# Three-layer graph convolution, then eight-head adjacency-weighted attention, with residual normalisation

A Trainium2 kernel in raw Bass, and a series of changes to it. Each change is traced through the code, then its result is given.

The kernel pipelines graphs: iteration b computes attention for graph b in 32 slots while 26 numbered jobs build the next graph's convolution, projections and values in three PSUM banks (`job_ps`), and x is split for the graph after that. The tensor engine runs `scores`, `turn`, `context`, the jobs and `out_product`; the scalar engine runs exponentials and copies, the vector engine masking, splits, reciprocals and normalisation, GpSimd the shifts and powers, and the sync engine the DMAs. The operands of the job and score matmuls are split into high and low F32R parts whose products are summed. After the set-up, hand-overs are semaphores whose wait values `due` computes from the graph number and a count inside the graph. The Trainium skill's page "PSUM — Partial Sum Buffer" states that ScalarE, VectorE and GpSimdE queues are strict FIFO and that matmuls complete in program order, so a count names all earlier work of its engine.

## The inputs

The reference program's inputs, by name, type and shape:

~~~text
x: float32 [16, 512, 256]
adj: float32 [16, 512, 512]
L0_gnn_W1: float32 [256, 256]
L0_gnn_b1: float32 [256]
L0_gnn_W2: float32 [256, 256]
L0_gnn_b2: float32 [256]
L0_gnn_W3: float32 [256, 256]
L0_gnn_b3: float32 [256]
L1_gnn_Wq: float32 [256, 256]
L1_gnn_bq: float32 [256]
L1_gnn_Wk: float32 [256, 256]
L1_gnn_bk: float32 [256]
L1_gnn_Wv: float32 [256, 256]
L1_gnn_bv: float32 [256]
L1_gnn_Wo: float32 [256, 256]
L1_gnn_bo: float32 [256]
~~~

## The kernel

This version passes the check below.

~~~python
from contextlib import ExitStack
import numpy as np
import concourse.bass as bass
from concourse import mybir
F32 = mybir.dt.float32
F32R = mybir.dt.float32r
ALU = mybir.AluOpType
ACT = mybir.ActivationFunctionType
P = 128
HEADS = 8
EPS = 1e-5
ADJ_T, AX, H1, S2, H2, S3, OUT3, X_T, K0, Q0, V, K1, Q1 = 0, 4, 6, 8, 10, 12, 14, 18, 20, 21, 22, 24, 25
JOBS = 26
JOB_BANKS = 3
BANK = [j % JOB_BANKS for j in range(JOBS)]
PARTS = [2 if j in (AX, AX + 1, H2, H2 + 1) else 1 for j in range(JOBS)]
PLAN = {
    0: [(0, 0), (1, 0)], 1: [(2, 0), (3, 0)],
    2: [(AX, 0)], 3: [(AX, 1)], 4: [(AX + 1, 0)], 6: [(AX + 1, 1)],
    7: [(H1, 0)], 8: [(H1 + 1, 0)],
    10: [(S2, 0)], 11: [(S2 + 1, 0)],
    12: [(H2, 0)], 14: [(H2, 1)], 15: [(H2 + 1, 0)], 16: [(H2 + 1, 1)],
    18: [(S3, 0)], 19: [(S3 + 1, 0)],
    20: [(OUT3, 0)], 21: [(OUT3 + 1, 0)], 22: [(OUT3 + 2, 0)], 23: [(OUT3 + 3, 0)],
    25: [(X_T, 0), (X_T + 1, 0)],
    26: [(K0, 0)], 27: [(Q0, 0)], 28: [(V, 0)], 29: [(V + 1, 0)], 30: [(K1, 0)], 31: [(Q1, 0)],
}
assert [x for i in sorted(PLAN) for x in PLAN[i]] == [(j, k) for j in range(JOBS) for k in range(PARTS[j])]
RELU_JOBS = (H1, H1 + 1, H2, H2 + 1)
VECTOR_ONLY = (*range(OUT3, X_T), V, V + 1)
SCALAR_JOBS = [j for j in range(JOBS) if j not in VECTOR_ONLY]
EXP_LAG, TRANSPOSE_LAG = 1, 4
RINV_LAG, PV_LAG, CTX_LAG, WO_LAG, Y2_LAG, STATS2_LAG, NORM2_LAG = 6, 9, 9, 10, 11, 11, 12
NORM1_LAG = 1
SPLIT_X_SLOTS, LO_OF_X_SLOTS = (9, 13), (11, 14, 17, 18)
RESIDUAL_SLOTS, X_WITH_BIAS_SLOTS = (6, 10, 12, 15), (25, 26, 27, 29)
DRAIN_SLOTS = NORM2_LAG - 3
def gcn_attention_kernel(nc, x, adj, W1, b1, W2, b2, W3, b3, Wq, bq, Wk, bk, Wv, bv, Wo, bo, out):
    B, N, F = x.shape
    NT, FC = N // P, F // P
    DH = F // HEADS
    GROUP = P // DH
    GROUPS = HEADS // GROUP
    SLOTS = HEADS * NT
    STEPS = SLOTS // GROUP
    TERMS = P // DH
    assert (NT, FC, DH, GROUP, GROUPS, TERMS) == (4, 2, 32, 4, 2, 4)
    SCORE_SCALE = 2.0 * DH ** -0.5
    STACK_DMAS = 2 * TERMS
    ACT_COPIES = 3
    x_v = x.rearrange("b (t p) f -> b p t f", p=P)
    adj_v = adj.rearrange("b (t p) m -> b p t m", p=P)
    out_v = out.rearrange("b (t p) f -> b p t f", p=P)
    with ExitStack() as ctx:
        def sb(name, shape, dt=F32):
            return ctx.enter_context(nc.sbuf_tensor(name, shape, dt))
        def sem(name):
            return ctx.enter_context(nc.semaphore(name))
        ident = sb("ident", [P, P])
        adj_in = sb("adj_in", [P, NT, N])
        mask = sb("mask", [P, NT, N])
        adjT = [sb(f"adjT_{k}", [P, NT, N], F32R) for k in "hl"]
        x_in = sb("x_in", [P, NT, F])
        xs = [sb(f"xs_{k}", [P, NT, F], F32R) for k in "hl"]
        xb = sb("xb", [P, NT, F])
        prod = [sb(f"prod_{k}", [P, NT * F], F32R) for k in "hl"]
        hid = sb("hid", [P, FC, N])
        hids = [sb(f"hids_{k}", [P, FC, N], F32R) for k in "hl"]
        y1 = sb("y1", [P, 2, 2, F])
        xn = sb("xn", [P, NT, F])
        res = sb("res", [P, NT, F])
        qk = {t: [sb(f"{t}_{k}", [P, GROUPS, N], F32R) for k in "hl"] for t in "qk"}
        stack = {t: sb(f"{t}_stack", [P, HEADS, N], F32R) for t in "qk"}
        v_new = sb("v_new", [P, NT, F])
        v_use = sb("v_use", [P, NT, F])
        masked = sb("masked", [P, 2, N])
        probs = sb("probs", [P, 4, N])
        probsT = sb("probsT", [P, 2, GROUP, N])
        ctxT = sb("ctxT", [P, GROUPS, NT, P])
        rinvT = sb("rinvT", [P, P])
        y2 = sb("y2", [P, 2, F])
        out_sb = sb("out_sb", [P, 2, F])
        w_gcn = [sb(f"w_gcn_{k}", [P, 3, FC, F], F32R) for k in "hl"]
        w_qkv = [sb(f"w_qkv_{k}", [P, 3, FC, F], F32R) for k in "hl"]
        w_o = sb("w_o", [P, FC, F])
        b_cols = sb("b_cols", [P, 4, FC])
        b_rows = sb("b_rows", [P, 3, F])
        rowmax = sb("rowmax", [P, GROUP])
        shift = sb("shift", [P, GROUP])
        rowsum = sb("rowsum", [P, 2, GROUP])
        rinv = sb("rinv", [P, 2, GROUP])
        rinv_wide = sb("rinv_wide", [P, P])
        stats1 = sb("stats1", [P, 2, 2, 6])
        mv1 = sb("mv1", [P, 2, 2, 2])
        ve1 = sb("ve1", [P, 2, 2])
        rstd1 = sb("rstd1", [P, 2, 2])
        stats2 = sb("stats2", [P, 2, 6])
        mv2 = sb("mv2", [P, 2, 2])
        ve2 = sb("ve2", [P, 2, 1])
        rstd2 = sb("rstd2", [P, 2, 1])
        minus_half = sb("minus_half", [P, 2])
        staged = probsT[:, :, :, :].rearrange("p a h n -> p (a h n)")[:, 0:7 * FC * F]\
            .rearrange("p (w c f) -> p w c f", w=7, c=FC)
        b_staged = masked[0:2 * FC, :, 0:P]
        b_by_feature = masked[0:2 * FC, 0, P:2 * P]
        def ps(name):
            return ctx.enter_context(nc.psum_tensor(name, [P, N], F32))
        score_ps = [ps("score0"), ps("score1")]
        turn_ps = [ps("turn0"), ps("turn1")]
        ctx_ps = ps("ctx_ps")
        ctx_acc, rinv_ps, wo_ps = ctx_ps[:, 0:P], ctx_ps[:, P:2 * P], ctx_ps[:, 2 * P:2 * P + F]
        job_ps = [ps(f"job{k}") for k in range(JOB_BANKS)]
        w_loaded = sem("w_loaded")
        ident_zero, ident_ready = sem("ident_zero"), sem("ident_ready")
        b_ordered = sem("b_ordered")
        w_turned, w_hi, w_ready = sem("w_turned"), sem("w_hi"), sem("w_ready")
        x_loaded, adj_loaded = sem("x_loaded"), sem("adj_loaded")
        mask_loaded = [sem(f"mask_loaded{t}") for t in range(NT)]
        stack_ready = [sem(f"stack_ready{g}") for g in range(GROUPS)]
        v_ready = [sem(f"v_ready{g}") for g in range(GROUPS)]
        out_stored = [sem(f"out_stored{k}") for k in range(2)]
        x_hi, x_lo, xb_ready, res_ready = sem("x_hi"), sem("x_lo"), sem("xb_ready"), sem("res_ready")
        job_made, job_hi, job_done = sem("job_made"), sem("job_hi"), sem("job_done")
        hid_hi = sem("hid_hi")
        stats1_ready, mv1_ready = sem("stats1_ready"), sem("mv1_ready")
        ve1_ready, rstd1_ready, xn_ready = sem("ve1_ready"), sem("rstd1_ready"), sem("xn_ready")
        scores_made, masked_ready, shift_ready = sem("scores_made"), sem("masked_ready"), sem("shift_ready")
        probs_ready, turned = sem("probs_ready"), sem("turned")
        copied_act, copied_dve = sem("copied_act"), sem("copied_dve")
        rinv_raw, rinv_ready, pv_made, rinvT_ready, ctx_ready = (
            sem("rinv_raw"), sem("rinv_ready"), sem("pv_made"), sem("rinvT_ready"), sem("ctx_ready"))
        wo_made, y2_ready, stats2_ready, mv2_ready = (
            sem("wo_made"), sem("y2_ready"), sem("stats2_ready"), sem("mv2_ready"))
        ve2_ready, rstd2_ready, out_ready = sem("ve2_ready"), sem("rstd2_ready"), sem("out_ready")
        def exists(graph):
            b, off = graph
            return not isinstance(b, int) or 0 <= b + off < B
        def due(graph, per_graph, count):
            b, off = graph
            n = b * per_graph + (off * per_graph + count)
            return None if isinstance(n, int) and n <= 0 else n
        def held(eng, value):
            return eng.to_reg(value) if value is not None and not isinstance(value, int) else value
        def ago(b, slot, lag):
            return ((b, 0), slot - lag) if slot >= lag else ((b, -1), slot - lag + SLOTS)
        def iterations(eng, iteration, last_looped):
            iteration(-1)
            iteration(0)
            with eng.Fori(1, last_looped + 1) as b:
                iteration(b)
            for b in range(last_looped + 1, B):
                iteration(b)
            iteration(B)
        def slots(b):
            return range(DRAIN_SLOTS if isinstance(b, int) and b == B else SLOTS)
        def jobs_in(slot):
            return [j for j, part in PLAN.get(slot, []) if part == PARTS[j] - 1]
        def last_in_bank(j):
            return max(k if k < j else k - JOBS for k in range(JOBS) if k != j and BANK[k] == BANK[j])
        def scalar_count(j):
            return sum(k <= j for k in SCALAR_JOBS)
        def act_copies(slot):
            return ACT_COPIES * (slot // GROUP) + min(slot % GROUP, ACT_COPIES)
        def split_target(j):
            if j < AX:
                return [t[:, j, :] for t in adjT]
            if j < H1:
                return [t[:, (j - AX) * N:(j - AX + 1) * N] for t in prod]
            if S2 <= j < H2:
                return [t[:, (j - S2) * N:(j - S2 + 1) * N] for t in prod]
            if S3 <= j < OUT3:
                return [t[:, (j - S3) * N:(j - S3 + 1) * N] for t in prod]
            if X_T <= j < K0:
                return [t[:, j - X_T, :] for t in hids]
            raise ValueError(j)
        block = ctx.enter_context(nc.Block())
        @block.sync
        def _(sp):
            for n, w in enumerate((W1, W2, W3, Wq, Wk, Wv, Wo)):
                sp.dma_start(staged[:, n, :, :], w.rearrange("(c p) f -> p c f", p=P)).then_inc(w_loaded, 16)
            sp.dma_start(x_in[:], x_v[0]).then_inc(x_loaded, 16)
            sp.dma_start(adj_in[:], adj_v[0]).then_inc(adj_loaded, 16)
            for n, v in enumerate((b1, b2, bq, bk)):
                sp.dma_start(b_staged[FC * (n % 2):FC * (n % 2 + 1), n // 2, :], v.rearrange("(c p) -> c p", p=P)).then_inc(w_loaded, 16)
            for n, v in enumerate((b3, bv, bo)):
                sp.dma_start(b_rows[:, n, :], v.partition_broadcast(P)).then_inc(w_loaded, 16)
            def load_adj(b):
                if exists((b, 2)):
                    n = held(sp, due((b, 1), JOBS, ADJ_T + NT))
                    sp.wait_ge(ident_ready, 1)
                    sp.wait_ge(job_made, n)
                    sp.dma_start(adj_in[:], adj_v[b + 2]).then_inc(adj_loaded, 16)
            def load_x(b):
                if exists((b, 3)):
                    for used in (x_lo, xb_ready):
                        n = held(sp, due((b, 2), NT, NT))
                        sp.wait_ge(ident_ready, 1)
                        sp.wait_ge(used, n)
                    sp.dma_start(x_in[:], x_v[b + 3]).then_inc(x_loaded, 16)
            def load_mask(b, t):
                if exists((b, 1)):
                    if (n := held(sp, due((b, 0), SLOTS, SLOTS - (NT - 1 - t) * GROUP))) is not None:
                        sp.wait_ge(ident_ready, 1)
                        sp.wait_ge(masked_ready, n)
                    sp.dma_start(mask[:, t, :], adj_v[b + 1, :, t, :]).then_inc(mask_loaded[t], 16)
            def stack_group(b, g, t):
                if exists((b, 1)):
                    n = held(sp, due((b, 1), JOBS, {"k": (K0, K1), "q": (Q0, Q1)}[t][g] + 1))
                    sp.wait_ge(ident_ready, 1)
                    sp.wait_ge(job_done, n)
                    if (n := held(sp, due((b, 0), SLOTS, SLOTS // GROUPS * (g + 1)))) is not None:
                        sp.wait_ge(ident_ready, 1)
                        sp.wait_ge(scores_made, n)
                    for term in range(TERMS):
                        part = qk[t][term % 2 if t == "q" else term // 2]
                        sp.dma_start(
                            stack[t][DH * term:DH * (term + 1), GROUP * g:GROUP * (g + 1), :].bitcast(F32),
                            part[:, g, :].bitcast(F32)).then_inc(stack_ready[g], 16)
            def copy_v(b, g):
                if exists((b, 1)):
                    n = held(sp, due((b, 1), JOBS, V + 2))
                    sp.wait_ge(ident_ready, 1)
                    sp.wait_ge(job_done, n)
                    if (n := held(sp, due((b, 0), STEPS, NT * (g + 1)))) is not None:
                        sp.wait_ge(ident_ready, 1)
                        sp.wait_ge(pv_made, n)
                    cols = slice(g * P, (g + 1) * P)
                    sp.dma_start(v_use[:, :, cols], v_new[:, :, cols]).then_inc(v_ready[g], 16)
            def store(graph, t):
                if exists(graph):
                    b, off = graph
                    n = held(sp, due(graph, NT, t + 1))
                    sp.wait_ge(ident_ready, 1)
                    sp.wait_ge(out_ready, n)
                    sp.dma_start(out_v[b + off, :, t, :], out_sb[:, t % 2, :]).then_inc(out_stored[t % 2], 16)
            def iteration(b):
                load_mask_of_previous = not isinstance(b, int) or b >= 0
                if load_mask_of_previous:
                    stack_group(b - 1, 1, "k")
                    store((b, -1), 1)
                    stack_group(b - 1, 1, "q")
                    load_mask(b - 1, NT - 1)
                    store((b, -1), 2)
                load_adj(b)
                if load_mask_of_previous:
                    copy_v(b - 1, 1)
                    store((b, -1), 3)
                if isinstance(b, int) and b == B:
                    return
                load_mask(b, 0)
                load_mask(b, 1)
                stack_group(b, 0, "k")
                stack_group(b, 0, "q")
                load_mask(b, 2)
                store((b, 0), 0)
                copy_v(b, 0)
                load_x(b)
            load_x(-2)
            iterations(sp, iteration, B - 4)
            for k in range(2):
                n = held(sp, due((B - 1, 0), 16 * NT // 2, 16 * NT // 2))
                sp.wait_ge(ident_ready, 1)
                sp.wait_ge(out_stored[k], n)
        @block.tensor
        def _(pe):
            def three(dst, lhs, rhs, chunks, part=0, parts=1, sources=None):
                for c in range(chunks // parts * part, chunks // parts * (part + 1)):
                    if sources is not None:
                        graph, of_chunk = sources
                        pe.wait_ge(job_done, due(graph, JOBS, of_chunk[c] + 1))
                    for i, j in ((0, 0), (0, 1), (1, 0)):
                        last = pe.matmul(dst, lhs(i, c), rhs(j, c), start=(c == 0 and i + j == 0),
                                         stop=(c == chunks - 1 and i == 1))
                return last
            axT_part = [t[:].rearrange("p (c n) -> p c n", c=FC) for t in prod]
            sup_part = [t[:].rearrange("p (t f) -> p t f", t=NT) for t in prod]
            pe.wait_ge(w_loaded, 16 * 14)
            pe.wait_ge(ident_ready, 1)
            for n, bank in enumerate((*job_ps, score_ps[0])):
                for e in range(FC):
                    for c in range(FC):
                        last = pe.transpose(bank[:, (FC * e + c) * P:(FC * e + c + 1) * P],
                                            staged[:, 3 + n, c, e * P:(e + 1) * P], ident[:])
                last.then_inc(w_turned, 1)
            pe.transpose(score_ps[1][:, 0:2 * FC], b_staged[:, 0, :], ident[0:2 * FC, 0:2 * FC])
            pe.wait_ge(b_ordered, 1)
            pe.transpose(score_ps[1][:, 2 * FC:4 * FC], b_by_feature,
                         ident[0:2 * FC, 0:2 * FC]).then_inc(w_turned, 1)
            def job(b, j, part):
                graph = (b, 1)
                if not exists(graph):
                    return
                bank = job_ps[BANK[j]]
                if part == 0 and (n := due(graph, JOBS, last_in_bank(j) + 1)) is not None:
                    pe.wait_ge(job_done, n)
                if j == ADJ_T:
                    pe.wait_ge(adj_loaded, due(graph, 16, 16))
                by_chunk = {AX: (0, 1, 2, 3), H1: (AX, AX + 1), S2: (H1, H1 + 1), H2: (S2, S2, S2 + 1, S2 + 1),
                            S3: (H2, H2 + 1), OUT3: (S3, S3, S3 + 1, S3 + 1), K0: (X_T, X_T + 1)}.get(j)
                sources = None if by_chunk is None else (graph, by_chunk)
                if j < AX:
                    for t in range(NT):
                        last = pe.transpose(bank[:, t * P:(t + 1) * P],
                                            adj_in[:, t, j * P:(j + 1) * P], ident[:])
                elif j < H1:
                    if j == AX and part == 0:
                        pe.wait_ge(x_hi, due(graph, 2, 2))
                        pe.wait_ge(x_lo, due(graph, NT, NT))
                    f = j - AX
                    last = three(bank[:], lambda i, m: xs[i][:, m, f * P:(f + 1) * P],
                                 lambda i, m: adjT[i][:, m, :], NT, part, PARTS[j], sources)
                elif j < S2:
                    f = j - H1
                    last = three(bank[:], lambda i, c: w_gcn[i][:, 0, c, f * P:(f + 1) * P],
                                 lambda i, c: axT_part[i][:, c, :], FC, sources=sources)
                elif j < H2 or S3 <= j < OUT3:
                    layer = 1 if j < H2 else 2
                    for t in range(2):
                        n = 2 * (j - (S2 if j < H2 else S3)) + t
                        last = three(bank[:, t * F:(t + 1) * F],
                                     lambda i, c: hids[i][:, c, n * P:(n + 1) * P],
                                     lambda i, c: w_gcn[i][:, layer, c, :], FC, sources=sources)
                elif j < S3:
                    f = j - H2
                    last = three(bank[:], lambda i, m: sup_part[i][:, m, f * P:(f + 1) * P],
                                 lambda i, m: adjT[i][:, m, :], NT, part, PARTS[j], sources)
                elif j < X_T:
                    n = j - OUT3
                    last = three(bank[:, 0:F],
                                 lambda i, m: adjT[i][:, m, n * P:(n + 1) * P],
                                 lambda i, m: sup_part[i][:, m, :], NT, sources=sources)
                elif j < K0:
                    if j == X_T:
                        pe.wait_ge(xn_ready, due(graph, NT, NT))
                    for t in range(NT):
                        last = pe.transpose(bank[:, t * P:(t + 1) * P],
                                            xn[:, t, (j - X_T) * P:(j - X_T + 1) * P], ident[:])
                elif j in (V, V + 1):
                    for t in range(2):
                        n = 2 * (j - V) + t
                        last = three(bank[:, t * F:(t + 1) * F],
                                     lambda i, c: hids[i][:, c, n * P:(n + 1) * P],
                                     lambda i, c: w_qkv[i][:, 2, c, :], FC)
                else:
                    g = 0 if j < V else 1
                    w = 0 if j in (Q0, Q1) else 1
                    last = three(bank[:], lambda i, c: w_qkv[i][:, w, c, g * P:(g + 1) * P],
                                 lambda i, c: hids[i][:, c, :], FC, sources=sources)
                if part == PARTS[j] - 1:
                    last.then_inc(job_made, 1)
            def scores(b, i):
                graph = (b, 0)
                if not exists(graph):
                    return
                step, h = divmod(i, GROUP)
                g, t = divmod(step, NT)
                if i % (SLOTS // GROUPS) == 0:
                    pe.wait_ge(stack_ready[g], due(graph, 16 * STACK_DMAS, 16 * STACK_DMAS))
                if (n := due(graph, SLOTS, i - 1)) is not None:
                    pe.wait_ge(masked_ready, n)
                head = GROUP * g + h
                pe.matmul(score_ps[i % 2][:], stack["q"][:, head, t * P:(t + 1) * P],
                          stack["k"][:, head, :], start=True, stop=True).then_inc(scores_made, 1)
            def turn(b, i):
                graph, k = ago(b, i, TRANSPOSE_LAG)
                if not exists(graph):
                    return
                pe.wait_ge(probs_ready, due(graph, SLOTS, k + 1))
                if (k - 2) % GROUP < ACT_COPIES:
                    if (n := due(graph, ACT_COPIES * STEPS, act_copies(k - 1))) is not None:
                        pe.wait_ge(copied_act, n)
                else:
                    if (n := due(graph, STEPS, (k - 1) // GROUP)) is not None:
                        pe.wait_ge(copied_dve, n)
                for c in range(NT):
                    last = pe.transpose(turn_ps[k % 2][:, c * P:(c + 1) * P],
                                        probs[:, k % 4, c * P:(c + 1) * P], ident[:])
                last.then_inc(turned, 1)
            def context(b, i):
                if (i - PV_LAG) % GROUP:
                    return
                graph, k = ago(b, i, PV_LAG)
                if not exists(graph):
                    return
                step = k // GROUP
                g, t = divmod(step, NT)
                pe.wait_ge(copied_act, due(graph, ACT_COPIES * STEPS, ACT_COPIES * (step + 1)))
                pe.wait_ge(copied_dve, due(graph, STEPS, step + 1))
                if t == 0:
                    pe.wait_ge(v_ready[g], due(graph, 16, 16))
                if (n := due(graph, STEPS, step)) is not None:
                    pe.wait_ge(ctx_ready, n)
                if (n := due(graph, NT, max(step - NT, 0))) is not None:
                    pe.wait_ge(y2_ready, n)
                for c in range(NT):
                    for h in range(GROUP):
                        col = g * P + DH * h
                        pe.matmul(ctx_acc[DH * h:DH * (h + 1), :], v_use[:, c, col:col + DH],
                                  probsT[:, step % 2, h, c * P:(c + 1) * P],
                                  start=(c == 0), stop=(c == NT - 1), tile_position=(0, DH * h))
                pe.wait_ge(rinv_ready, due(graph, STEPS, step + 1))
                pe.transpose(rinv_ps, rinv_wide[:], ident[:]).then_inc(pv_made, 1)
            def out_product(b, i):
                if (i - WO_LAG) % GROUP:
                    return
                graph, k = ago(b, i, WO_LAG)
                step = k // GROUP
                g, t = divmod(step, NT)
                if not exists(graph) or g != GROUPS - 1:
                    return
                pe.wait_ge(ctx_ready, due(graph, STEPS, step + 1))
                for e in range(FC):
                    last = pe.matmul(wo_ps, ctxT[:, e, t, :], w_o[:, e, :], start=(e == 0), stop=(e == FC - 1))
                last.then_inc(wo_made, 1)
            def iteration(b):
                for i in slots(b):
                    scores(b, i)
                    turn(b, i)
                    context(b, i)
                    for j, part in PLAN.get(i, []):
                        job(b, j, part)
                    out_product(b, i)
            pe.wait_ge(w_ready, 9)
            iterations(pe, iteration, B - 2)
        @block.scalar
        def _(act):
            def copy_turned(b, i):
                graph, k = ago(b, i, TRANSPOSE_LAG)
                step, h = divmod(k, GROUP)
                if not exists(graph) or h >= ACT_COPIES:
                    return
                act.wait_ge(turned, due(graph, SLOTS, k + 1))
                if (n := due(graph, STEPS, step - 1)) is not None:
                    act.wait_ge(pv_made, n)
                act.activation(probsT[:, step % 2, h, :], turn_ps[k % 2][:], ACT.Copy).then_inc(copied_act, 1)
            def exponentials(b, i):
                graph, k = ago(b, i, EXP_LAG)
                if not exists(graph):
                    return
                step, h = divmod(k, GROUP)
                act.wait_ge(shift_ready, due(graph, SLOTS, k + 1))
                if (n := due(graph, SLOTS, k - 3)) is not None:
                    act.wait_ge(turned, n)
                if h == 0 and (n := due(graph, STEPS, step - 1)) is not None:
                    act.wait_ge(rinv_raw, n)
                act.activation(probs[:, k % 4, :], masked[:, k % 2, :], ACT.Exp, bias=shift[:, h:h + 1],
                               scale=SCORE_SCALE, accum_out=rowsum[:, step % 2, h:h + 1]).then_inc(probs_ready, 1)
            def job(b, j):
                graph = (b, 1)
                if not exists(graph) or j in VECTOR_ONLY:
                    return
                bank = job_ps[BANK[j]][:]
                act.wait_ge(job_made, due(graph, JOBS, j + 1))
                if j in RELU_JOBS:
                    layer, f = (0, j - H1) if j < S2 else (1, j - H2)
                    if (n := due(graph, JOBS, S2 if layer else H2 + 2 - JOBS)) is not None:
                        act.wait_ge(job_done, n)
                    act.activation(hid[:, f, :], bank, ACT.Relu, bias=b_cols[:, layer, f:f + 1]).then_inc(job_hi, 1)
                elif j in (K0, Q0, K1, Q1):
                    g = 0 if j < V else 1
                    t = "q" if j in (Q0, Q1) else "k"
                    if (n := due(graph, 16 * STACK_DMAS, 0)) is not None:
                        act.wait_ge(stack_ready[g], n)
                    act.activation(qk[t][0][:, g, :], bank, ACT.Identity,
                                   bias=b_cols[:, 2 + (t == "k"), g:g + 1]).then_inc(job_hi, 1)
                else:
                    act.activation(split_target(j)[0], bank, ACT.Copy).then_inc(job_hi, 1)
            def split_x(b, k):
                graph = (b, 2)
                if exists(graph):
                    act.wait_ge(x_loaded, due(graph, 16, 16))
                    if (n := due((b, 1), JOBS, AX + 2)) is not None:
                        act.wait_ge(job_made, n)
                    half = slice(2 * k, 2 * k + 2)
                    act.activation(xs[0][:, half, :], x_in[:, half, :], ACT.Copy).then_inc(x_hi, 1)
            def iteration(b):
                for i in slots(b):
                    copy_turned(b, i)
                    exponentials(b, i)
                    if i in SPLIT_X_SLOTS:
                        split_x(b, SPLIT_X_SLOTS.index(i))
                    for j in jobs_in(i):
                        job(b, j)
            for k in range(2):
                split_x(-2, k)
            act.wait_ge(w_ready, 9)
            iterations(act, iteration, B - 3)
        @block.vector
        def _(dve):
            dve.wait_ge(w_loaded, 16 * 14)
            dve.tensor_copy(b_by_feature.rearrange("n (d h) -> n d h", h=GROUP),
                            b_staged[:, 1, :].rearrange("n (h d) -> n d h", h=GROUP)).then_inc(b_ordered, 1)
            dve.tensor_copy(w_gcn[0][:], staged[:, 0:3, :, :]).then_inc(w_hi, 1)
            dve.wait_ge(w_hi, 1)
            dve.tensor_tensor(w_gcn[1][:], staged[:, 0:3, :, :], w_gcn[0][:].bitcast(F32),
                              ALU.subtract).then_inc(w_ready, 1)
            for n, bank in enumerate((*job_ps, score_ps[0])):
                turned_w = bank[:].rearrange("p (e f) -> p e f", e=FC)
                dve.wait_ge(w_turned, n + 1)
                for e in range(FC if n < 3 else 0):
                    split = "(g h d) -> g d h" if n < 2 else "(g h d) -> g h d"
                    hi, lo = (w_qkv[i][:, n, e, :].rearrange("p (g a b) -> p g a b", g=GROUPS,
                                                             a=DH if n < 2 else GROUP) for i in range(2))
                    src = turned_w[:, e, :].rearrange(f"p {split}".replace("-> ", "-> p "), g=GROUPS, h=GROUP)
                    dve.tensor_copy(hi, src).then_inc(w_hi, 1)
                    dve.wait_ge(w_hi, FC * n + e + 2)
                    dve.tensor_tensor(lo, src, hi.bitcast(F32), ALU.subtract).then_inc(w_ready, 1)
                if n == 3:
                    dve.tensor_copy(w_o[:], turned_w).then_inc(w_ready, 1)
            dve.wait_ge(w_turned, 5)
            dve.tensor_copy(b_cols[:].rearrange("p n c -> p (n c)"), score_ps[1][:, 0:4 * FC]).then_inc(w_ready, 1)
            def mask_scores(b, i):
                graph = (b, 0)
                if not exists(graph):
                    return
                t = i // GROUP % NT
                made = held(dve, due(graph, SLOTS, i + 1))
                used = held(dve, due(graph, SLOTS, i - 1))
                loaded = held(dve, due(graph, 16, 16))
                dve.wait_ge(ident_ready, 1)
                dve.wait_ge(scores_made, made)
                if used is not None:
                    dve.wait_ge(probs_ready, used)
                if i % GROUP == 0 and i < SLOTS // GROUPS:
                    dve.wait_ge(mask_loaded[t], loaded)
                dve.tensor_tensor_reduce(masked[:, i % 2, :], score_ps[i % 2][:], mask[:, t, :], 1.0,
                                         float(np.finfo(np.float32).min), ALU.mult, ALU.max,
                                         rowmax[:, i % GROUP:i % GROUP + 1]).then_inc(masked_ready, 1)
            def copy_turned(b, i):
                graph, k = ago(b, i, TRANSPOSE_LAG)
                step, h = divmod(k, GROUP)
                if not exists(graph) or h < ACT_COPIES:
                    return
                dve.wait_ge(turned, due(graph, SLOTS, k + 1))
                if (n := due(graph, STEPS, step - 1)) is not None:
                    dve.wait_ge(pv_made, n)
                dve.tensor_copy(probsT[:, step % 2, h, :], turn_ps[k % 2][:]).then_inc(copied_dve, 1)
            def reciprocals(b, i):
                if (i - RINV_LAG) % GROUP:
                    return
                graph, k = ago(b, i, RINV_LAG)
                if not exists(graph):
                    return
                step = k // GROUP
                dve.wait_ge(probs_ready, due(graph, SLOTS, GROUP * (step + 1)))
                dve.reciprocal(rinv[:, step % 2, :], rowsum[:, step % 2, :]).then_inc(rinv_raw, 1)
            def widen_reciprocals(b, i):
                if (i - RINV_LAG) % GROUP:
                    return
                graph, k = ago(b, i, RINV_LAG)
                if not exists(graph):
                    return
                step = k // GROUP
                dve.wait_ge(rinv_raw, due(graph, STEPS, step + 1))
                if (n := due(graph, STEPS, step)) is not None:
                    dve.wait_ge(pv_made, n)
                dve.tensor_copy(rinv_wide[:].rearrange("p (h d) -> p h d", h=GROUP),
                                rinv[:, step % 2, :].unsqueeze(2).to_broadcast([P, GROUP, DH]))\
                    .then_inc(rinv_ready, 1)
            def copy_reciprocals(b, i):
                if (i - CTX_LAG) % GROUP:
                    return
                graph, k = ago(b, i, CTX_LAG)
                if not exists(graph):
                    return
                step = k // GROUP
                g, t = divmod(step, NT)
                dve.wait_ge(pv_made, due(graph, STEPS, step + 1))
                dve.tensor_copy(rinvT[:], rinv_ps).then_inc(rinvT_ready, 1)
            def normalise_context(b, i):
                if (i - CTX_LAG) % GROUP:
                    return
                graph, k = ago(b, i, CTX_LAG)
                if not exists(graph):
                    return
                step = k // GROUP
                g, t = divmod(step, NT)
                dve.wait_ge(rinvT_ready, due(graph, STEPS, step + 1))
                dve.tensor_tensor(ctxT[:, g, t, :], ctx_acc, rinvT[:], ALU.mult).then_inc(ctx_ready, 1)
            def residual2(b, i):
                if (i - Y2_LAG) % GROUP:
                    return
                graph, k = ago(b, i, Y2_LAG)
                g, t = divmod(k // GROUP, NT)
                if not exists(graph) or g != GROUPS - 1:
                    return
                dve.wait_ge(wo_made, due(graph, NT, t + 1))
                dve.wait_ge(res_ready, due(graph, NT, NT))
                dve.tensor_tensor(y2[:, t % 2, :], wo_ps, res[:, t, :], ALU.add).then_inc(y2_ready, 1)
            def moments2(b, i):
                if (i - STATS2_LAG) % GROUP:
                    return
                graph, k = ago(b, i, STATS2_LAG)
                g, t = divmod(k // GROUP, NT)
                if not exists(graph) or g != GROUPS - 1:
                    return
                dve.wait_ge(y2_ready, due(graph, NT, t + 1))
                dve.bn_stats(stats2[:, t % 2, :], y2[:, t % 2, :]).then_inc(stats2_ready, 1)
            def variance2(b, i):
                if (i - STATS2_LAG) % GROUP:
                    return
                graph, k = ago(b, i, STATS2_LAG)
                g, t = divmod(k // GROUP, NT)
                if not exists(graph) or g != GROUPS - 1:
                    return
                n = held(dve, due(graph, NT, t + 1))
                dve.wait_ge(ident_ready, 1)
                dve.wait_ge(stats2_ready, n)
                dve.bn_aggr(mv2[:, t % 2, :], stats2[:, t % 2, :]).then_inc(mv2_ready, 1)
            def normalise2(b, i):
                if (i - NORM2_LAG) % GROUP:
                    return
                graph, k = ago(b, i, NORM2_LAG)
                g, t = divmod(k // GROUP, NT)
                if not exists(graph) or g != GROUPS - 1:
                    return
                dve.wait_ge(rstd2_ready, due(graph, NT, t + 1))
                if (n := due(graph, 16 * NT // 2, 16 * (t // 2))) is not None:
                    dve.wait_ge(out_stored[t % 2], n)
                dve.tensor_scalar(out_sb[:, t % 2, :], y2[:, t % 2, :], mv2[:, t % 2, 0:1], rstd2[:, t % 2, 0:1],
                                  ALU.subtract, ALU.mult).then_inc(out_ready, 1)
            def job(b, j):
                graph = (b, 1)
                if not exists(graph):
                    return
                bank = job_ps[BANK[j]][:]
                if j in VECTOR_ONLY:
                    dve.wait_ge(job_made, due(graph, JOBS, j + 1))
                else:
                    dve.wait_ge(job_hi, due(graph, len(SCALAR_JOBS), scalar_count(j)))
                if j in RELU_JOBS:
                    f = j - (H1 if j < S2 else H2)
                    order = (H1, H1 + 1, H2, H2 + 1).index(j)
                    dve.tensor_copy(hids[0][:, f, :], hid[:, f, :]).then_inc(hid_hi, 1)
                    dve.wait_ge(hid_hi, due(graph, len(RELU_JOBS), order + 1))
                    dve.tensor_tensor(hids[1][:, f, :], hid[:, f, :], hids[0][:, f, :].bitcast(F32),
                                      ALU.subtract).then_inc(job_done, 1)
                elif j in (K0, Q0, K1, Q1):
                    g = 0 if j < V else 1
                    t = "q" if j in (Q0, Q1) else "k"
                    dve.scalar_tensor_tensor(out=qk[t][1][:, g, :], in0=bank,
                                             scalar=b_cols[:, 2 + (t == "k"), g:g + 1],
                                             in1=qk[t][0][:, g, :].bitcast(F32),
                                             op0=ALU.add, op1=ALU.subtract).then_inc(job_done, 1)
                elif j in (V, V + 1):
                    for g in range(GROUPS):
                        if (n := due(graph, 16, 0)) is not None:
                            dve.wait_ge(v_ready[g], n)
                    n = 2 * (j - V)
                    dve.tensor_tensor(v_new[:, n:n + 2, :], bank.rearrange("p (t f) -> p t f", t=2),
                                      b_rows[:, 1:2, :].to_broadcast([P, 2, F]), ALU.add).then_inc(job_done, 1)
                else:
                    hi, lo = split_target(j)
                    dve.tensor_tensor(lo, bank, hi.bitcast(F32), ALU.subtract).then_inc(job_done, 1)
            def residual1(b, t):
                graph = (b, 1)
                if not exists(graph):
                    return
                a, k = divmod(t, 2)
                dve.wait_ge(job_made, due(graph, JOBS, OUT3 + t + 1))
                dve.wait_ge(xb_ready, due(graph, NT, t + 1))
                dve.tensor_tensor(y1[:, a, k, :], job_ps[BANK[OUT3 + t]][:, 0:F], xb[:, t, :],
                                  ALU.add).then_inc(job_done, 1)
            def moments1(b, t):
                graph = (b, 1)
                if not exists(graph):
                    return
                a, k = divmod(t, 2)
                dve.wait_ge(job_done, due(graph, JOBS, OUT3 + t + 1))
                dve.bn_stats(stats1[:, a, k, :], y1[:, a, k, :]).then_inc(stats1_ready, 1)
            def variance1(b, t):
                graph = (b, 1)
                if not exists(graph):
                    return
                a, k = divmod(t, 2)
                n = held(dve, due(graph, NT, t + 1))
                dve.wait_ge(ident_ready, 1)
                dve.wait_ge(stats1_ready, n)
                dve.bn_aggr(mv1[:, a, k, :], stats1[:, a, k, :]).then_inc(mv1_ready, 1)
            def normalise1(b, a):
                graph = (b, 1)
                if not exists(graph):
                    return
                dve.wait_ge(rstd1_ready, due(graph, 2, a + 1))
                if (n := due(graph, NT, 0)) is not None:
                    dve.wait_ge(res_ready, n)
                for t in range(2):
                    dve.tensor_scalar(xn[:, 2 * a + t, :], y1[:, a, t, :], mv1[:, a, t, 0:1],
                                      rstd1[:, a, t:t + 1], ALU.subtract, ALU.mult).then_inc(xn_ready, 1)
            def iteration(b):
                for i in slots(b):
                    outs = [j - OUT3 for j in jobs_in(i) if OUT3 <= j < X_T]
                    mask_scores(b, i)
                    for a in range(2):
                        if OUT3 + 2 * a + 1 in jobs_in(i - NORM1_LAG):
                            normalise1(b, a)
                    reciprocals(b, i)
                    copy_reciprocals(b, i)
                    for t in outs:
                        residual1(b, t)
                    copy_turned(b, i)
                    widen_reciprocals(b, i)
                    normalise_context(b, i)
                    for t in outs:
                        moments1(b, t)
                    residual2(b, i)
                    for j in jobs_in(i):
                        if not OUT3 <= j < X_T:
                            job(b, j)
                    moments2(b, i)
                    for t in outs:
                        variance1(b, t)
                    normalise2(b, i)
                    variance2(b, i)
            iterations(dve, iteration, B - 2)
        @block.gpsimd
        def _(pool):
            pool.memset(ident[:], 0.0).then_inc(ident_zero, 1)
            pool.memset(minus_half[:], -0.5).then_inc(ident_zero, 1)
            pool.wait_ge(ident_zero, 2)
            pool.affine_select(out=ident[:], in_=ident[:], compare_op=ALU.not_equal, fill=1.0, base=0,
                               pattern=[[-1, P]], channel_multiplier=1).then_inc(ident_ready, 1)
            def shifts(b, i):
                graph = (b, 0)
                if exists(graph):
                    h = i % GROUP
                    n = held(pool, due(graph, SLOTS, i + 1))
                    pool.wait_ge(ident_ready, 1)
                    pool.wait_ge(masked_ready, n)
                    pool.tensor_scalar(shift[:, h:h + 1], rowmax[:, h:h + 1], -SCORE_SCALE, None,
                                       ALU.mult).then_inc(shift_ready, 1)
            def lo_of_x(b, t):
                graph = (b, 2)
                if exists(graph):
                    pool.wait_ge(x_hi, due(graph, 2, t // 2 + 1))
                    pool.tensor_tensor(xs[1][:, t, :], x_in[:, t, :], xs[0][:, t, :].bitcast(F32),
                                       ALU.subtract).then_inc(x_lo, 1)
            def x_with_bias(b, t):
                graph = (b, 2)
                if exists(graph):
                    if (n := due((b, 1), JOBS, X_T)) is not None:
                        pool.wait_ge(job_done, n)
                    pool.tensor_tensor(xb[:, t, :], x_in[:, t, :], b_rows[:, 0, :], ALU.add).then_inc(xb_ready, 1)
            def residual(b, t):
                graph = (b, 0)
                if exists(graph):
                    pool.wait_ge(xn_ready, due(graph, NT, NT))
                    if (n := due(graph, NT, 0)) is not None:
                        pool.wait_ge(y2_ready, n)
                    pool.tensor_tensor(res[:, t, :], xn[:, t, :], b_rows[:, 2, :], ALU.add).then_inc(res_ready, 1)
            def rstd_1(b, a):
                graph = (b, 1)
                if exists(graph):
                    n = held(pool, due(graph, NT, 2 * a + 2))
                    pool.wait_ge(ident_ready, 1)
                    pool.wait_ge(mv1_ready, n)
                    pool.tensor_scalar(ve1[:, a, :], mv1[:, a, :, 1], EPS, None, ALU.add).then_inc(ve1_ready, 1)
                    pool.wait_ge(ve1_ready, due(graph, 2, a + 1))
                    pool.tensor_tensor(rstd1[:, a, :], ve1[:, a, :], minus_half[:], ALU.pow).then_inc(rstd1_ready, 1)
            def rstd_2(b, i):
                if (i - STATS2_LAG) % GROUP:
                    return
                graph, k = ago(b, i, STATS2_LAG)
                g, t = divmod(k // GROUP, NT)
                if not exists(graph) or g != GROUPS - 1:
                    return
                n = held(pool, due(graph, NT, t + 1))
                pool.wait_ge(ident_ready, 1)
                pool.wait_ge(mv2_ready, n)
                pool.tensor_scalar(ve2[:, t % 2, :], mv2[:, t % 2, 1:2], EPS, None, ALU.add).then_inc(ve2_ready, 1)
                pool.wait_ge(ve2_ready, due(graph, NT, t + 1))
                pool.tensor_tensor(rstd2[:, t % 2, :], ve2[:, t % 2, :], minus_half[:, 0:1],
                                   ALU.pow).then_inc(rstd2_ready, 1)
            def iteration(b):
                for i in slots(b):
                    shifts(b, i)
                    rstd_2(b, i)
                    if i in LO_OF_X_SLOTS:
                        lo_of_x(b, LO_OF_X_SLOTS.index(i))
                    if i in X_WITH_BIAS_SLOTS:
                        x_with_bias(b, X_WITH_BIAS_SLOTS.index(i))
                    if i in RESIDUAL_SLOTS:
                        residual(b, RESIDUAL_SLOTS.index(i))
                    for a in range(2):
                        if OUT3 + 2 * a + 1 in jobs_in(i):
                            rstd_1(b, a)
            pool.wait_ge(w_loaded, 16 * 14)
            for t in range(NT):
                lo_of_x(-2, t)
            for t in range(NT):
                x_with_bias(-2, t)
            iterations(pool, iteration, B - 3)
_INS = ["x", "adj", "L0_gnn_W1", "L0_gnn_b1", "L0_gnn_W2", "L0_gnn_b2", "L0_gnn_W3", "L0_gnn_b3",
        "L1_gnn_Wq", "L1_gnn_bq", "L1_gnn_Wk", "L1_gnn_bk", "L1_gnn_Wv", "L1_gnn_bv", "L1_gnn_Wo", "L1_gnn_bo"]
def kernel(**inputs):
    import concourse.bacc as _bacc
    from concourse.bass_utils import run_bass_kernel_spmd as _run
    nc = _bacc.Bacc("TRN2", target_bir_lowering=False, num_devices=1)
    arrays, args = {}, []
    for name in _INS:
        a = np.ascontiguousarray(inputs[name])
        arrays[f"in_{name}"] = a
        args.append(nc.dram_tensor(f"in_{name}", a.shape, mybir.dt.from_np(a.dtype), kind="ExternalInput").ap())
    out = nc.dram_tensor("out", inputs["x"].shape, F32, kind="ExternalOutput").ap()
    gcn_attention_kernel(nc, *args, out)
    r = _run(nc, [arrays], core_ids=[0])
    return r.results[0]["out"]
~~~

## The check

Each version is built for the chip and then run in the instruction-level simulator with its race detector on. The run must end, and the outputs must be finite and agree with the reference within bounds. A version can fail by a data race (a PSUM bank conflict among them), a semaphore race, a deadlock, NaN or inf, wrong values, a read of memory that it has not written, or a refusal by the build. The simulator fills memory that was never written with NaN and refuses most reads of bytes that still belong to an earlier tile.

## Change 1, to the kernel above

~~~diff
--- before.py
+++ after.py
@@ -12,11 +12,11 @@
 ADJ_T, AX, H1, S2, H2, S3, OUT3, X_T, K0, Q0, V, K1, Q1 = 0, 4, 6, 8, 10, 12, 14, 18, 20, 21, 22, 24, 25
 JOBS = 26
 JOB_BANKS = 3
-BANK = [j % JOB_BANKS for j in range(JOBS)]
+BANK = [(j + (j >= X_T)) % JOB_BANKS for j in range(JOBS)]
 PARTS = [2 if j in (AX, AX + 1, H2, H2 + 1) else 1 for j in range(JOBS)]
 PLAN = {
     0: [(0, 0), (1, 0)], 1: [(2, 0), (3, 0)],
-    2: [(AX, 0)], 3: [(AX, 1)], 4: [(AX + 1, 0)], 6: [(AX + 1, 1)],
+    2: [(AX, 0)], 3: [(AX, 1)], 5: [(AX + 1, 0)], 6: [(AX + 1, 1)],
     7: [(H1, 0)], 8: [(H1 + 1, 0)],
     10: [(S2, 0)], 11: [(S2 + 1, 0)],
     12: [(H2, 0)], 14: [(H2, 1)], 15: [(H2 + 1, 0)], 16: [(H2 + 1, 1)],
@@ -47,6 +47,7 @@
     assert (NT, FC, DH, GROUP, GROUPS, TERMS) == (4, 2, 32, 4, 2, 4)
     SCORE_SCALE = 2.0 * DH ** -0.5
     STACK_DMAS = 2 * TERMS
+    MASKED = 4
     ACT_COPIES = 3
     x_v = x.rearrange("b (t p) f -> b p t f", p=P)
     adj_v = adj.rearrange("b (t p) m -> b p t m", p=P)
@@ -73,7 +74,7 @@
         stack = {t: sb(f"{t}_stack", [P, HEADS, N], F32R) for t in "qk"}
         v_new = sb("v_new", [P, NT, F])
         v_use = sb("v_use", [P, NT, F])
-        masked = sb("masked", [P, 2, N])
+        masked = sb("masked", [P, MASKED, N])
         probs = sb("probs", [P, 4, N])
         probsT = sb("probsT", [P, 2, GROUP, N])
         ctxT = sb("ctxT", [P, GROUPS, NT, P])
@@ -330,9 +331,9 @@
                                  lambda i, m: adjT[i][:, m, n * P:(n + 1) * P],
                                  lambda i, m: sup_part[i][:, m, :], NT, sources=sources)
                 elif j < K0:
-                    if j == X_T:
-                        pe.wait_ge(xn_ready, due(graph, NT, NT))
                     for t in range(NT):
+                        if j == X_T:
+                            pe.wait_ge(xn_ready, due(graph, NT, t + 1))
                         last = pe.transpose(bank[:, t * P:(t + 1) * P],
                                             xn[:, t, (j - X_T) * P:(j - X_T + 1) * P], ident[:])
                 elif j in (V, V + 1):
@@ -417,9 +418,9 @@
                     scores(b, i)
                     turn(b, i)
                     context(b, i)
+                    out_product(b, i)
                     for j, part in PLAN.get(i, []):
                         job(b, j, part)
-                    out_product(b, i)
             pe.wait_ge(w_ready, 9)
             iterations(pe, iteration, B - 2)
         @block.scalar
@@ -443,7 +444,7 @@
                     act.wait_ge(turned, n)
                 if h == 0 and (n := due(graph, STEPS, step - 1)) is not None:
                     act.wait_ge(rinv_raw, n)
-                act.activation(probs[:, k % 4, :], masked[:, k % 2, :], ACT.Exp, bias=shift[:, h:h + 1],
+                act.activation(probs[:, k % 4, :], masked[:, k % MASKED, :], ACT.Exp, bias=shift[:, h:h + 1],
                                scale=SCORE_SCALE, accum_out=rowsum[:, step % 2, h:h + 1]).then_inc(probs_ready, 1)
             def job(b, j):
                 graph = (b, 1)
@@ -523,7 +524,7 @@
                     dve.wait_ge(probs_ready, used)
                 if i % GROUP == 0 and i < SLOTS // GROUPS:
                     dve.wait_ge(mask_loaded[t], loaded)
-                dve.tensor_tensor_reduce(masked[:, i % 2, :], score_ps[i % 2][:], mask[:, t, :], 1.0,
+                dve.tensor_tensor_reduce(masked[:, i % MASKED, :], score_ps[i % 2][:], mask[:, t, :], 1.0,
                                          float(np.finfo(np.float32).min), ALU.mult, ALU.max,
                                          rowmax[:, i % GROUP:i % GROUP + 1]).then_inc(masked_ready, 1)
             def copy_turned(b, i):
@@ -691,14 +692,14 @@
                 for i in slots(b):
                     outs = [j - OUT3 for j in jobs_in(i) if OUT3 <= j < X_T]
                     mask_scores(b, i)
-                    for a in range(2):
-                        if OUT3 + 2 * a + 1 in jobs_in(i - NORM1_LAG):
+                    if OUT3 + 3 in jobs_in(i - NORM1_LAG):
+                        for a in range(2):
                             normalise1(b, a)
                     reciprocals(b, i)
                     copy_reciprocals(b, i)
+                    copy_turned(b, i)
                     for t in outs:
                         residual1(b, t)
-                    copy_turned(b, i)
                     widen_reciprocals(b, i)
                     normalise_context(b, i)
                     for t in outs:
~~~

The change shifts the job banks from `X_T` on, gives `masked` four slots, waits for `xn` tile by tile, and moves several calls and one `PLAN` entry. Two things are to be checked: whether `last_in_bank` still names the latest earlier user of each `job_ps` bank, and whether `out_product`, now ahead of `job`, waits only for a `ctx_ready` that needs no later tensor-engine work.

Under the new `BANK`, jobs 15, 16 and 17 use banks 0, 1 and 2; jobs 18, 19 and 20 use 1, 2 and 0; jobs 21 to 25 use 1, 2, 0, 1, 2. `last_in_bank` searches that same list: 16 for job 18, 17 for job 19, 15 for job 20, and 23 − 26 = −3 for job 0. Job 18 thus waits for `job_done` of 17 in its graph. The vector engine raises `job_done` in job order, after the bank's last read, so each count frees the bank from its latest earlier user.

For step s, `out_product` stands at slot 4s + 10 and waits for `ctx_ready` of s + 1. `normalise_context` raises it at vector slot 4s + 9, after `context` at tensor slot 4s + 9 has raised `pv_made`. For steps 4 to 7 those vector slots are 25, 29, 1 and 5, where `normalise_context` precedes every `job` call. No tensor job of slot 4s + 10 is needed.

`masked` is written and read at `% MASKED`, and a `probs_ready` count of i − 1 includes score i − 4, the slot's old occupant. `normalise1` raises `xn_ready` once per tile, in tile order, and `copy_turned` waits for a `turn` that stands ahead of the jobs in its tensor slot.

Verdict: it passes the check.

Result: the version passed the check.

## Change 2, to the kernel above

~~~diff
--- before.py
+++ after.py
@@ -544,20 +544,13 @@
                 step = k // GROUP
                 dve.wait_ge(probs_ready, due(graph, SLOTS, GROUP * (step + 1)))
                 dve.reciprocal(rinv[:, step % 2, :], rowsum[:, step % 2, :]).then_inc(rinv_raw, 1)
-            def widen_reciprocals(b, i):
-                if (i - RINV_LAG) % GROUP:
-                    return
-                graph, k = ago(b, i, RINV_LAG)
-                if not exists(graph):
-                    return
-                step = k // GROUP
                 dve.wait_ge(rinv_raw, due(graph, STEPS, step + 1))
                 if (n := due(graph, STEPS, step)) is not None:
                     dve.wait_ge(pv_made, n)
                 dve.tensor_copy(rinv_wide[:].rearrange("p (h d) -> p h d", h=GROUP),
                                 rinv[:, step % 2, :].unsqueeze(2).to_broadcast([P, GROUP, DH]))\
                     .then_inc(rinv_ready, 1)
-            def copy_reciprocals(b, i):
+            def normalise_context(b, i):
                 if (i - CTX_LAG) % GROUP:
                     return
                 graph, k = ago(b, i, CTX_LAG)
@@ -567,14 +560,6 @@
                 g, t = divmod(step, NT)
                 dve.wait_ge(pv_made, due(graph, STEPS, step + 1))
                 dve.tensor_copy(rinvT[:], rinv_ps).then_inc(rinvT_ready, 1)
-            def normalise_context(b, i):
-                if (i - CTX_LAG) % GROUP:
-                    return
-                graph, k = ago(b, i, CTX_LAG)
-                if not exists(graph):
-                    return
-                step = k // GROUP
-                g, t = divmod(step, NT)
                 dve.wait_ge(rinvT_ready, due(graph, STEPS, step + 1))
                 dve.tensor_tensor(ctxT[:, g, t, :], ctx_acc, rinvT[:], ALU.mult).then_inc(ctx_ready, 1)
             def residual2(b, i):
@@ -596,13 +581,6 @@
                     return
                 dve.wait_ge(y2_ready, due(graph, NT, t + 1))
                 dve.bn_stats(stats2[:, t % 2, :], y2[:, t % 2, :]).then_inc(stats2_ready, 1)
-            def variance2(b, i):
-                if (i - STATS2_LAG) % GROUP:
-                    return
-                graph, k = ago(b, i, STATS2_LAG)
-                g, t = divmod(k // GROUP, NT)
-                if not exists(graph) or g != GROUPS - 1:
-                    return
                 n = held(dve, due(graph, NT, t + 1))
                 dve.wait_ge(ident_ready, 1)
                 dve.wait_ge(stats2_ready, n)
@@ -661,18 +639,8 @@
                 dve.wait_ge(xb_ready, due(graph, NT, t + 1))
                 dve.tensor_tensor(y1[:, a, k, :], job_ps[BANK[OUT3 + t]][:, 0:F], xb[:, t, :],
                                   ALU.add).then_inc(job_done, 1)
-            def moments1(b, t):
-                graph = (b, 1)
-                if not exists(graph):
-                    return
-                a, k = divmod(t, 2)
                 dve.wait_ge(job_done, due(graph, JOBS, OUT3 + t + 1))
                 dve.bn_stats(stats1[:, a, k, :], y1[:, a, k, :]).then_inc(stats1_ready, 1)
-            def variance1(b, t):
-                graph = (b, 1)
-                if not exists(graph):
-                    return
-                a, k = divmod(t, 2)
                 n = held(dve, due(graph, NT, t + 1))
                 dve.wait_ge(ident_ready, 1)
                 dve.wait_ge(stats1_ready, n)
@@ -689,29 +657,22 @@
                                       rstd1[:, a, t:t + 1], ALU.subtract, ALU.mult).then_inc(xn_ready, 1)
             def iteration(b):
                 for i in slots(b):
-                    outs = [j - OUT3 for j in jobs_in(i) if OUT3 <= j < X_T]
                     mask_scores(b, i)
                     for a in range(2):
                         if OUT3 + 2 * a + 1 in jobs_in(i - NORM1_LAG):
                             normalise1(b, a)
+                    for j in jobs_in(i):
+                        if OUT3 <= j < X_T:
+                            residual1(b, j - OUT3)
+                    copy_turned(b, i)
                     reciprocals(b, i)
-                    copy_reciprocals(b, i)
-                    for t in outs:
-                        residual1(b, t)
-                    copy_turned(b, i)
-                    widen_reciprocals(b, i)
                     normalise_context(b, i)
-                    for t in outs:
-                        moments1(b, t)
                     residual2(b, i)
                     for j in jobs_in(i):
                         if not OUT3 <= j < X_T:
                             job(b, j)
                     moments2(b, i)
-                    for t in outs:
-                        variance1(b, t)
                     normalise2(b, i)
-                    variance2(b, i)
             iterations(dve, iteration, B - 2)
         @block.gpsimd
         def _(pool):
~~~

The change merges `widen_reciprocals` into `reciprocals`, `copy_reciprocals` into `normalise_context`, and `moments1`, `variance1` and `variance2` into their predecessors, then reorders the vector `iteration`. Two things are to be checked: whether every instruction of the removed functions is still issued once per step or tile, and whether the `pv_made` and `job_made` waits, in their new order, can be met without vector work queued behind them.

The widening shared the guard `(i - RINV_LAG) % GROUP` with the reciprocal, `variance2` shared `STATS2_LAG` and its g test with `moments2`, and `moments1` and `variance1` ran once per tile like `residual1`. The copy into `rinvT` and the multiply both used `CTX_LAG`, and one `def normalise_context(b, i):` now holds both. `iteration` calls all four merged functions. Per graph, `rinv_ready` and `rinvT_ready` rise 8 times, and `stats1_ready`, `mv1_ready` and `mv2_ready` rise 4 times, which matches STEPS and NT in their waits.

`reciprocals` for step s, at slot 4s + 6, needs `pv_made` of s from `context` at tensor slot 4s + 5. That call's waits name no vector work later than slot 4s + 3. `normalise_context` at 4s + 9 likewise needs none later than slot 4s + 7.

`residual1` now precedes both in slots 20 to 23. Its jobs 14 to 17 need banks freed by jobs 11 to 14 and sources finished at slot 19. At tensor slot 21, `context` ahead of job 15 needs vector slots 17 to 19. No wait names vector work queued behind it.

Verdict: it passes the check.

Result: the version passed the check.

## Change 3, on top of change 2

~~~diff
--- before.py
+++ after.py
@@ -544,6 +544,13 @@
                 step = k // GROUP
                 dve.wait_ge(probs_ready, due(graph, SLOTS, GROUP * (step + 1)))
                 dve.reciprocal(rinv[:, step % 2, :], rowsum[:, step % 2, :]).then_inc(rinv_raw, 1)
+            def widen_reciprocals(b, i):
+                if (i - RINV_LAG) % GROUP:
+                    return
+                graph, k = ago(b, i, RINV_LAG)
+                if not exists(graph):
+                    return
+                step = k // GROUP
                 dve.wait_ge(rinv_raw, due(graph, STEPS, step + 1))
                 if (n := due(graph, STEPS, step)) is not None:
                     dve.wait_ge(pv_made, n)
~~~

The change puts the header of `widen_reciprocals` back into the body of `reciprocals`, so that the code after the reciprocal belongs to a separate function. Two things are to be checked: whether `rinv_raw` still rises once per step for the reuse of `rowsum` in `exponentials`, and whether every step still writes `rinv_wide` and raises `rinv_ready` for the wait in `context`.

`reciprocals` keeps `dve.reciprocal(rinv[:, step % 2, :], rowsum[:, step % 2, :]).then_inc(rinv_raw, 1)` above the new header and acts at slot 4s + 6, once per step. `exponentials` for the first score of step s, at slot 4s + 1, asks for `rinv_raw` of s − 1, raised at slot 4s − 2. That place holds.

The lines below the header, ending in `.then_inc(rinv_ready, 1)`, are now the body of `widen_reciprocals`. In the version it starts from, the vector `iteration` calls `copy_turned`, `reciprocals` and `normalise_context` in turn, without `widen_reciprocals`, and the diff adds no call. The copy into `rinv_wide` is never issued and `rinv_ready` stays 0.

At slot 9 of graph 0, `context` waits for `rinv_ready` of 1 ahead of the transpose that raises `pv_made`. The vector engine, in `normalise_context` at its slot 9, waits for `pv_made` of 1. `masked_ready` stays at 10, and `shifts` at slot 10 needs 11. No instruction is left that raises `rinv_ready`: a deadlock. That transpose would also read unwritten `rinv_wide`, but its wait comes first.

Verdict: it deadlocks.

Result: the version deadlocked.

~~~text
DeadlockException: Deadlock detected!
simulate(): machine quiescent with 14 timeline(s) still parked — deadlock:
  The program has branches, so an instruction said to be still to come may never run.
  Core 0: PE is stuck at I-968 (Matmult, kernel.py:402): rinv_ready (Sem140) is 0 and must be >= 1. Nothing found on this core adds to it.
  Core 0: DVE is stuck at I-4183 (TensorCopy, kernel.py:569): pv_made (Sem141) is 0 and must be >= 1. PE I-968 (Matmult, kernel.py:402) would add 1, but PE is stuck at it; 23 more instructions would add to it.
  Core 0: PL is stuck at I-5312 (TensorScalarPtr, kernel.py:698): masked_ready (Sem133) is 10 and must be >= 11. DVE I-6017 (ISA, kernel.py:526) would add 1, but comes 4 instructions a
~~~

## Change 4, to the kernel above

~~~diff
--- before.py
+++ after.py
@@ -330,9 +330,9 @@
                                  lambda i, m: adjT[i][:, m, n * P:(n + 1) * P],
                                  lambda i, m: sup_part[i][:, m, :], NT, sources=sources)
                 elif j < K0:
-                    if j == X_T:
-                        pe.wait_ge(xn_ready, due(graph, NT, NT))
                     for t in range(NT):
+                        if j == X_T:
+                            pe.wait_ge(xn_ready, due(graph, NT, t + 1))
                         last = pe.transpose(bank[:, t * P:(t + 1) * P],
                                             xn[:, t, (j - X_T) * P:(j - X_T + 1) * P], ident[:])
                 elif j in (V, V + 1):
@@ -691,14 +691,14 @@
                 for i in slots(b):
                     outs = [j - OUT3 for j in jobs_in(i) if OUT3 <= j < X_T]
                     mask_scores(b, i)
-                    for a in range(2):
-                        if OUT3 + 2 * a + 1 in jobs_in(i - NORM1_LAG):
+                    if OUT3 + 3 in jobs_in(i - NORM1_LAG):
+                        for a in range(2):
                             normalise1(b, a)
                     reciprocals(b, i)
                     copy_reciprocals(b, i)
+                    copy_turned(b, i)
                     for t in outs:
                         residual1(b, t)
-                    copy_turned(b, i)
                     widen_reciprocals(b, i)
                     normalise_context(b, i)
                     for t in outs:
~~~

The change runs both `normalise1` calls in the slot after the last output job, lets the `X_T` transposes wait per `xn` tile, and moves `copy_turned` ahead of `residual1`. Two things are to be checked: whether each `xn_ready` count covers the tile its transpose reads, and whether `y1`, `mv1` and `rstd1` for the first pair stay intact until the later `normalise1`.

`normalise1` with a = 0 writes `xn` tiles 0 and 1, then a = 1 writes tiles 2 and 3, and each instruction raises `xn_ready` by 1. The calls stand in that order on the strict FIFO vector queue. The transpose of tile t in `X_T` waits for `due(graph, NT, t + 1)`, which is 4 per earlier graph plus t + 1. So the count includes the write of tile t, and `X_T + 1` follows the wait for all four on the tensor queue.

`y1`, `mv1` and `rstd1` are all indexed by a. Tiles 2 and 3, at slots 22 and 23, write only a = 1, and `rstd_1` at slot 23 writes `rstd1[:, 1, :]`. Both calls run at slot 24, after `rstd1_ready` counts of 1 and 2. The next write to a = 0 is `residual1` of the next graph at slot 20, whose `job_made` comes after the tensor engine passed this graph's `xn_ready` waits. The first pair stays intact.

`copy_turned` meets `residual1` only at slot 23. It needs `turn` of score 19, which precedes job 17 in that tensor slot, so the swap blocks nothing.

Verdict: it passes the check.

Result: the version passed the check.
